# A change to a kernel

A Trainium2 kernel in Tile for eight cores. Each change is traced through the code before it is run; then its result is given, and at the end why.

## The reference

~~~python
import numpy as np
import jax
import jax.numpy as jnp
def _softmax(x, axis=-1):
    return jax.nn.softmax(x, axis=axis)
def _gelu(x):
    return jax.nn.gelu(x, approximate=True)
def _silu(x):
    return jax.nn.silu(x)
def _sigmoid(x):
    return jax.nn.sigmoid(x)
def _layernorm(x, axis=-1, eps=1e-05):
    m = jnp.mean(x, axis=axis, keepdims=True)
    v = jnp.var(x, axis=axis, keepdims=True)
    return (x - m) / jnp.sqrt(v + eps)
def _scatter_add(tgt, idx, src, axis=0):
    return tgt.at[idx].add(src)
def _segment_sum(src, seg, n):
    return jax.ops.segment_sum(src, seg, n)
kernel_name = 'mk_macaron_d1_jaxref_r4_4761e6'
def setup_float32(seed: int=0):
    np.random.seed(seed)
    _w = jnp.asarray
    def _L0_attn_setup():
        import jax, jax.numpy as jnp
        import numpy as np
        H = 256
        B_SZ = 4
        L = 512
        key = jax.random.key(0)
        ks = jax.random.split(key, 7)
        s_in = 1.0 / np.sqrt(H)
        x = jax.random.normal(ks[0], (B_SZ, L, H), dtype=jnp.float32)
        W_proj = jax.random.uniform(ks[1], (4 * H, H), minval=-s_in, maxval=s_in, dtype=jnp.float32)
        W_delta = jax.random.uniform(ks[2], (H, H), minval=-s_in, maxval=s_in, dtype=jnp.float32)
        b_delta = jax.random.uniform(ks[3], (H,), minval=-s_in, maxval=s_in, dtype=jnp.float32)
        A = 0.02 * jax.random.normal(ks[4], (1, 1, H), dtype=jnp.float32)
        Bp = 0.02 * jax.random.normal(ks[5], (1, H, 1), dtype=jnp.float32)
        D = jnp.ones((1,), dtype=jnp.float32)
        return {'x': x, 'W_proj': W_proj, 'A': A, 'Bp': Bp, 'D': D, 'W_delta': W_delta, 'b_delta': b_delta}
    _L0_attn_in = _L0_attn_setup()
    def _L0_ffn_setup():
        import math
        import jax, jax.numpy as jnp
        import numpy as np
        CAPACITY_FACTOR = 1.25
        key = jax.random.key(0)
        ks = jax.random.split(key, 5)
        B, S, H, F, E = (4, 1024, 256, 256, 32)
        scale_in = 1.0 / math.sqrt(H)
        scale_mid = 1.0 / math.sqrt(F)
        return {'x': jax.random.normal(ks[0], (B, S, H), dtype=jnp.float32), 'w_router': jax.random.normal(ks[1], (H, E), dtype=jnp.float32) * scale_in, 'w_gate': jax.random.normal(ks[2], (E, H, F), dtype=jnp.float32) * scale_in, 'w_up': jax.random.normal(ks[3], (E, H, F), dtype=jnp.float32) * scale_in, 'w_down': jax.random.normal(ks[4], (E, F, H), dtype=jnp.float32) * scale_mid}
    _L0_ffn_in = _L0_ffn_setup()
    _d = {'L0_attn_x': _L0_attn_in['x'], 'L0_attn_W_proj': _L0_attn_in['W_proj'], 'L0_attn_A': _L0_attn_in['A'], 'L0_attn_Bp': _L0_attn_in['Bp'], 'L0_attn_D': _L0_attn_in['D'], 'L0_attn_W_delta': _L0_attn_in['W_delta'], 'L0_attn_b_delta': _L0_attn_in['b_delta'], 'L0_ffn_w_router': _L0_ffn_in['w_router'], 'L0_ffn_w_gate': _L0_ffn_in['w_gate'], 'L0_ffn_w_up': _L0_ffn_in['w_up'], 'L0_ffn_w_down': _L0_ffn_in['w_down']}
    _x0 = _d['L0_attn_x']
    _d['L0_attn_x'] = jax.random.normal(jax.random.fold_in(jax.random.key(0), 1), (8, 2048, 256), dtype=_x0.dtype)
    del _x0
    return _d
def reference_float32(L0_attn_x, L0_attn_W_proj, L0_attn_A, L0_attn_Bp, L0_attn_D, L0_attn_W_delta, L0_attn_b_delta, L0_ffn_w_router, L0_ffn_w_gate, L0_ffn_w_up, L0_ffn_w_down):
    def _L0_attn_ref(x, W_proj, A, Bp, D, W_delta, b_delta):
        import jax, jax.numpy as jnp
        import numpy as np
        H = 256
        B_SZ = 4
        L = 512
        h = x.shape[-1]
        proj = x @ W_proj.T
        delta, Bs, Cs, residual = jnp.split(proj, 4, axis=-1)
        delta = jax.nn.softplus(delta @ W_delta.T + b_delta)
        A1 = A[0, 0]
        B1 = Bp[0, :, 0]
        dA = jnp.exp(delta * A1) * B1
        dB = jnp.cumsum(delta * B1, axis=1)
        uC = jnp.sum(x * Cs, axis=1, keepdims=True)
        Csum = jnp.sum(Cs, axis=1, keepdims=True)
        y = dA * uC + dB * Csum
        return y + residual * D
    def _L0_ffn_ref(x, w_router, w_gate, w_up, w_down):
        import math
        import jax, jax.numpy as jnp
        import numpy as np
        CAPACITY_FACTOR = 1.25
        B, S, H = x.shape
        E = w_gate.shape[0]
        T = B * S
        C = int(math.ceil(CAPACITY_FACTOR * T / E))
        xt = x.reshape(T, H)
        logits = xt @ w_router
        probs = jax.nn.softmax(logits, axis=-1)
        top1 = jnp.argmax(probs, axis=-1)
        gate = jnp.take_along_axis(probs, top1[:, None], axis=1)[:, 0]
        onehot = jax.nn.one_hot(top1, E, dtype=jnp.int32)
        pos = jnp.cumsum(onehot, axis=0)[jnp.arange(T), top1] - 1
        accepted = pos < C
        slot = jnp.where(accepted, top1 * C + pos, E * C)
        buf = jnp.zeros((E * C + 1, H), dtype=x.dtype).at[slot].set(xt)
        buf = buf[:E * C].reshape(E, C, H)
        g = jnp.einsum('ech,ehf->ecf', buf, w_gate)
        u = jnp.einsum('ech,ehf->ecf', buf, w_up)
        y = jnp.einsum('ecf,efh->ech', jax.nn.silu(g) * u, w_down)
        out_tok = y.reshape(E * C, H)[jnp.clip(slot, 0, E * C - 1)]
        out_tok = jnp.where(accepted[:, None], out_tok * gate[:, None], 0.0)
        return (xt + out_tok).reshape(B, S, H)
    x = L0_attn_x
    x = x + 0.5 * _L0_ffn_ref(_layernorm(x, axis=-1), L0_ffn_w_router, L0_ffn_w_gate, L0_ffn_w_up, L0_ffn_w_down)
    x = x + _L0_attn_ref(_layernorm(x, axis=-1), L0_attn_W_proj, L0_attn_A, L0_attn_Bp, L0_attn_D, L0_attn_W_delta, L0_attn_b_delta)
    x = x + 0.5 * _L0_ffn_ref(_layernorm(x, axis=-1), L0_ffn_w_router, L0_ffn_w_gate, L0_ffn_w_up, L0_ffn_w_down)
    return x
_drawn_inputs = setup_float32
def setup_float32(seed=0):
    import zlib
    import numpy as np
    out = dict(_drawn_inputs(seed))
    spreads = {}
    factors = {}
    for name, (base, spread) in spreads.items():
        noise = np.random.default_rng([zlib.crc32(name.encode()), seed]).standard_normal(out[name].shape)
        drawn = base * np.exp(spread * noise) if base else spread * noise
        out[name] = jnp.asarray(drawn.astype(out[name].dtype))
    for name, factor in factors.items():
        out[name] = (out[name] * factor).astype(out[name].dtype)
    return out
def setup_inputs():
    return {k: jnp.asarray(v).astype(jnp.bfloat16) for k, v in setup_float32(0).items()}
def reference(**inputs):
    out = reference_float32(**{k: v.astype(jnp.float32) for k, v in inputs.items()})
    return jax.tree.map(lambda v: v.astype(jnp.bfloat16), out)
~~~

## The kernel

This version passes the check below. Parts that the changes do not touch are left out, as marked.

~~~python
import contextlib
import numpy as np
from concourse import mybir, bass
from concourse.libnrt import (
    PhysicalAddress,
    get_dma_mask_from_physical,
    logical_to_physical_core_id,
)
dt = mybir.dt
AF = mybir.ActivationFunctionType
ALU = mybir.AluOpType
AX = mybir.AxisListType
P, H, E, NT, L = 128, 256, 32, 16, 2048
NG, GT = 4, 4
CAP = 640
OV = 15
NB = 48
EPS = 1e-5
F32, BF, I32 = dt.float32, dt.bfloat16, dt.int32
# ... lines 20 to 22 left out
class K:
    pass
LNEXP = "natural_log_exp_and_others"
def load_consts(k):
    nc, cp = k.nc, k.cp
    ident = np.eye(P, dtype=np.float32)
    tri = np.triu(np.ones((P, P), np.float32), 1)
    rev = np.tile((E - np.arange(E)).astype(np.float32), (P, 1))
    pidx = np.arange(P, dtype=np.float32)[:, None]
    oio = np.tile(np.arange(OV, dtype=np.float32), (P, 1))
    eio = np.tile(np.arange(E, dtype=np.float32), (P, 1))
    packed = np.concatenate([ident, tri, rev, pidx, oio, eio], 1)
# ... lines 35 to 39 left out
    k.pidx = ct[:, 2 * P + E : 2 * P + E + 1]
    q = 2 * P + E + 1
    k.oio = ct[:, q : q + OV]
    k.eio = ct[:, q + OV : q + OV + E]
# ... lines 44 to 47 left out
    k.ones = cp.tile([P, 512], BF, name="ones")
    nc.vector.memset(k.ones[:], 1.0)
# ... lines 50 to 55 left out
    before = np.zeros((8, P, 8), np.float32)
# ... lines 57 to 59 left out
    k.before = cp.tile([P, 8], F32, name="before")
    pid = nc.sync.partition_id()
    nc.sync.dma_start(
        out=k.before[:],
        in_=btab[bass.ds(pid, 1), :, :].rearrange("a p r -> (a p) r"),
# ... lines 65 to 70 left out
def sp_dma(k, out, in_):
    d = k.nc.sync.dma_start(out=out, in_=in_)
    if k.sp_last is not None:
        after(k, d, k.sp_last)
    k.sp_last = d
def load_expert_weights(k, q):
    for e0 in (4 * q, 4 * q + 2):
        es = slice(e0, e0 + 2)
        for kk in range(2):
            rows = slice(kk * P, (kk + 1) * P)
            for s, name in ((2 * kk, "L0_ffn_w_gate"), (2 * kk + 1, "L0_ffn_w_up"), (4 + kk, "L0_ffn_w_down")):
                sp_dma(k, k.W[:, es, s, :], k.ins[name][es, rows, :].rearrange("e p f -> p e f"))
def load_blocks(k, f, q):
    xrows = f.xbuf[:, :].rearrange("(e r) h -> r e h", r=L)
    if q == 0:
        f.xbs = [k.sp.tile([P, 16, H], BF, name=n) for n in ("xlT", "dl")]
    sp_dma(k, f.xbs[q // 4][:, 4 * (q % 4) : 4 * (q % 4) + 4, :], xrows[0:P, 4 * q : 4 * q + 4, :])
def after(k, inst, prev):
    k.tc.add_manual_dep(
        inst.ins,
        prev.ins.name,
        mybir.DependencyInfo(mybir.DependencyClass.NoSync, mybir.DependencyReason.DATA),
        reason="phase order",
    )
def layernorm_group(k, src, g, dst, f=None):
    nc, sp = k.nc, k.sp
    st = sp.tile([P, GT, 6], F32, name="ln_st")
    mv = sp.tile([P, GT, 2], F32, name="ln_mv")
    for j in range(GT):
        nc.vector.bn_stats(st[:, j, :], src[:, g * GT + j, :])
# ... lines 101 to 103 left out
    if f is None:
        nc.vector.tensor_scalar(ve[:], mv[:, :, 1], EPS, None, ALU.add)
        k.pows.append(nc.gpsimd.tensor_tensor(rstd[:], ve[:], k.nhalf[:], ALU.pow))
    else:
        ln = nc.scalar.activation(ve[:], mv[:, :, 1], AF.Ln, bias=k.eps[:])
        if k.behind is not None:
            after(k, ln, k.behind)
        nc.scalar.activation(rstd[:], ve[:], AF.Exp, scale=-0.5)
    nb = sp.tile([P, GT], F32, name="ln_nb")
    nc.vector.scalar_tensor_tensor(nb[:], mv[:, :, 0], -1.0, rstd[:], ALU.mult, ALU.mult)
    for j in range(GT):
        if j:
            nc.scalar.activation(
                dst[:, g * GT + j, 0:H],
                src[:, g * GT + j, :],
                AF.Identity,
                bias=nb[:, j : j + 1],
                scale=rstd[:, j : j + 1],
            )
        else:
            nc.vector.tensor_scalar(
                dst[:, g * GT + j, 0:H],
                src[:, g * GT + j, :],
                rstd[:, j : j + 1],
                nb[:, j : j + 1],
                ALU.mult,
                ALU.add,
            )
    if f is not None:
        ts = slice(g * GT, (g + 1) * GT)
        nc.vector.tensor_scalar(f.hs[:, ts], rstd[:], 0.5, 1.0, ALU.mult, ALU.add)
        nc.vector.tensor_scalar(f.hb[:, ts], nb[:], 0.5, None, ALU.mult)
def transpose_group(k, src, g, dst):
    nc = k.nc
    tp = k.pp.tile([P, 2, GT, P], BF, name="pA")
    for kk in range(2):
        for j in range(GT):
            nc.tensor.transpose(tp[:, kk, j, :], src[:, g * GT + j, kk * P : (kk + 1) * P], k.ident[:])
    nc.scalar.copy(dst, tp[:].rearrange("p k j t -> p k (j t)"))
def ffn_front_group(k, f, g):
    nc, sp = k.nc, k.sp
    layernorm_group(k, f.src, g, f.xn, f)
    xnT = sp.tile([P, 2, GT * P], BF, name="xnT")
    transpose_group(k, f.xn, g, xnT[:])
    lg = k.pp.tile([P, GT, E], F32, name="pB")
    for j in range(GT):
        for kk in range(2):
            nc.tensor.matmul(
                lg[:, j, :], lhsT=xnT[:, kk, j * P : (j + 1) * P], rhs=k.wr[:, kk, :], start=kk == 0, stop=kk == 1
            )
    ts = slice(g * GT, (g + 1) * GT)
    mx = sp.tile([P, GT], F32, name="mx")
    nc.vector.tensor_reduce(mx[:], lg[:], AX.X, ALU.max)
    nc.vector.tensor_tensor(f.ds[:, ts, :], lg[:], mx[:].unsqueeze(2).to_broadcast([P, GT, E]), ALU.subtract)
    sc = sp.tile([P, GT, E], F32, name="sc")
    revb = k.rev.unsqueeze(1).to_broadcast([P, GT, E])
    nc.vector.scalar_tensor_tensor(sc[:], f.ds[:, ts, :], 0.0, revb, ALU.is_equal, ALU.mult)
    nc.vector.tensor_reduce(f.fi[:, ts], sc[:], AX.X, ALU.max)
    nc.vector.tensor_tensor(
        f.oh[:, ts, :], revb, f.fi[:, ts].unsqueeze(2).to_broadcast([P, GT, E]), ALU.is_equal
    )
    rk = k.pp.tile([P, GT, E], F32, name="pC")
    oh = f.oh
    t0 = g * GT
    nc.tensor.matmul(
        rk[:].rearrange("p j e -> p (j e)"),
        lhsT=k.ident[:],
        rhs=k.zero[:],
# ... lines 172 to 178 stand in the diff
            rhs=oh[:, t, :].unsqueeze(1).to_broadcast([P, GT, E]),
            start=False,
            stop=False,
            skip_group_check=True,
        )
    for j in range(1, GT):
        for jj in range(j):
            nc.tensor.matmul(
                rk[:, j, :],
                lhsT=k.ones[:, 0:P],
                rhs=oh[:, t0 + jj, :],
                start=False,
                stop=False,
                skip_group_check=True,
            )
    nc.tensor.matmul(
        rk[:].rearrange("p j e -> p (j e)"),
        lhsT=k.tri[:],
        rhs=oh[:, ts, :].rearrange("p j e -> p (j e)"),
        start=False,
        stop=True,
    )
    rs = sp.tile([P, GT, E], F32, name="rs")
    nc.vector.tensor_tensor(rs[:], rk[:], oh[:, ts, :], ALU.mult)
# ... lines 203 to 209 stand in the diff
            out_offset=bass.IndirectOffsetOnAxis(ap=f.ri[:, t0 + j : t0 + j + 1], axis=0),
            in_=f.xn[:, t0 + j, :],
            in_offset=None,
        )
        key = f"scatter{f.i}"
        k.tc.declare_no_dep(sc_i.ins, group=key, reason="each token has a row of its own")
        k.tc.add_to_no_dep_group(key, sc_i.ins)
def ffn_probs(k, f):
    nc, sp = k.nc, k.sp
    ex = sp.tile([P, NT, E], F32, name="sel")
    f.ex_last = nc.scalar.activation(ex[:], f.ds[:], AF.Exp)
    se = sp.tile([P, NT], F32, name="se")
    nc.vector.tensor_reduce(se[:], ex[:], AX.X, ALU.add)
    f.gt = sp.tile([P, NT], F32, name="gt")
# ... lines 224 to 238 stand in the diff
    nc, sp = k.nc, k.sp
    prv = sp.tile([P, 8, E], F32, name="prv")
    nc.vector.tensor_tensor(prv[:], f.every[:], k.before[:].unsqueeze(2).to_broadcast([P, 8, E]), ALU.mult)
    prior = sp.tile([P, E], F32, name="prior")
# ... lines 243 to 254 stand in the diff
    nc.vector.tensor_scalar(nb[:], c2[:], -float(f.skip), 0.0, ALU.add, ALU.max)
    cum = sp.tile([P, E], F32, name="cum")
    nc.vector.tensor_tensor_scan(cum[:], k.ones[:, 0:E], nb[:], 0.0, ALU.mult, ALU.add)
    bb = sp.tile([P, E], F32, name=f"bb{f.i}")
    nc.vector.tensor_tensor(bb[:], cum[:], nb[:], ALU.subtract)
    f.tot = sp.tile([P, 1], I32, name=f"tot{f.i}")
    nc.vector.tensor_copy(f.tot[:], cum[:, E - 1 : E])
    def col(name):
        return sp.tile([P, 1], F32, name=name)
    done, eo, bo, no = sp.tile([P, E], F32, name="done"), col("eo"), col("bo"), col("no")
    nc.vector.scalar_tensor_tensor(done[:], cum[:], k.pidx, k.ones[:, 0:E], ALU.is_le, ALU.mult, accum_out=eo[:])
# ... lines 266 to 272 stand in the diff
    nc.vector.scalar_tensor_tensor(vals[:, 0:1], eo[:], float(E), eo[:], ALU.is_lt, ALU.mult)
    nc.vector.scalar_tensor_tensor(vals[:, 1:2], eo[:], float(E), jo[:], ALU.is_lt, ALU.mult)
    lm = col("lm")
    nc.vector.scalar_tensor_tensor(lm[:], vals[:, 1:2], -float(P), no[:], ALU.mult, ALU.add)
    lm2 = col("lm2")
    nc.vector.tensor_scalar(lm2[:], lm[:], -1.0, 0.0, ALU.add, ALU.max)
    nc.vector.tensor_scalar(vals[:, 2:3], lm2[:], 127.0, None, ALU.min)
    dgv = sp.tile([P, 3, NB], BF, name="dgv")
    nc.vector.tensor_tensor(
        dgv[:],
        k.ident[:, 0:NB].unsqueeze(1).to_broadcast([P, 3, NB]),
        vals[:].unsqueeze(2).to_broadcast([P, 3, NB]),
        ALU.mult,
    )
    mp = k.pp.tile([P, 3, NB], F32, name="pB")
    nc.tensor.matmul(
        mp[:].rearrange("p a o -> p (a o)"),
        lhsT=k.ones[:, 0:P],
        rhs=dgv[:].rearrange("p a o -> p (a o)"),
        start=True,
        stop=True,
    )
# ... lines 295 to 301 stand in the diff
    nc.vector.scalar_tensor_tensor(f.orow[:], mp[:, 0, :], float(L), i2[:], ALU.mult, ALU.add)
    f.bb = bb
# ... lines 304 to 337 stand in the diff
    yos = [sp.tile([P, 16, H], BF, name=n) for n in ("cs", "xl")]
    for q in range(8):
        xb = f.xbs[q // 4][:, 4 * (q % 4) : 4 * (q % 4) + 4, :]
        yo = yos[q // 4][:, 4 * (q % 4) : 4 * (q % 4) + 4, :]
        for hf in range(2):
            e0 = 4 * q + 2 * hf
            tp = k.pp.tile([P, 2, 2, P], BF, name="pA")
            for b in range(2):
                for kk in range(2):
                    nc.tensor.transpose(tp[:, kk, b, :], xb[:, 2 * hf + b, kk * P : (kk + 1) * P], k.ident[:])
            xT = sp.tile([P, 2, 2, P], BF, name="xT")
            nc.vector.tensor_copy(xT[:], tp[:])
            gp = k.pp.tile([P, 2, 2, P], F32, name="pB")
            up = k.pp.tile([P, 2, 2, P], F32, name="pC")
            for dst, s in ((gp, 0), (up, 1)):
                for b in range(2):
                    for j in range(2):
                        for kk in range(2):
                            nc.tensor.matmul(
                                dst[:, b, j, :],
                                lhsT=W[:, e0 + b, 2 * kk + s, j * P : (j + 1) * P],
                                rhs=xT[:, kk, b, :],
# ... lines 360 to 362 left out
            si = sp.tile([P, 2, 2, P], BF, name="si")
            nc.scalar.activation(si[:], gp[:], AF.Silu)
            hT = sp.tile([P, 2, 2, P], BF, name="hT")
            nc.vector.tensor_tensor(hT[:], up[:], si[:], ALU.mult)
            yp = k.pp.tile([P, 2, H], F32, name="pD")
            for b in range(2):
                for j in range(2):
                    nc.tensor.matmul(
                        yp[:, b, :], lhsT=hT[:, b, j, :], rhs=W[:, e0 + b, 4 + j, :], start=j == 0, stop=j == 1
                    )
            ev = nc.scalar.copy(yo[:, 2 * hf : 2 * hf + 2, :], yp[:])
        nc.sync.dma_start(out=yrows[:, 4 * q : 4 * q + 4, :], in_=yo)
        if q % 2 == 1:
            ts = slice(q // 2 * GT, (q // 2 + 1) * GT)
            for t in range(ts.start, ts.stop):
                bs = nc.gpsimd.tensor_scalar(
                    f.base[:, t, :], f.src[:, t, :], f.hs[:, t : t + 1], f.hb[:, t : t + 1], ALU.mult, ALU.add
                )
                k.tc.add_manual_dep(
                    bs.ins,
                    ev.ins.name,
# ... lines 384 to 403 stand in the diff
            out_offset=None,
            in_=f.xbuf[:, :],
            in_offset=bass.IndirectOffsetOnAxis(ap=f.orow[:, o : o + 1], axis=0),
        )
    def first(o):
        tp = k.pp.tile([P, 2, P], BF, name="pA")
        for kk in range(2):
            nc.tensor.transpose(tp[:, kk, :], xb[o][:, kk * P : (kk + 1) * P], k.ident[:])
# ... lines 412 to 417 stand in the diff
                gu[:],
                lhsT=xT[o][:, kk, :],
                rhs=W[:, bass.ds(ev[o], 1), 2 * kk : 2 * kk + 2, :].rearrange("p a c f -> p (a c) f"),
                start=kk == 0,
                stop=kk == 1,
            )
        si = sp.tile([P, H], BF, name="si")
        nc.scalar.activation(si[:], gu[:, 0, :], AF.Silu)
        hh[o] = sp.tile([P, H], BF, name="hho")
        nc.vector.tensor_tensor(hh[o][:], gu[:, 1, :], si[:], ALU.mult)
    def third(o):
        tp2 = k.pp.tile([P, 2, P], BF, name="pC")
        for kk in range(2):
            nc.tensor.transpose(tp2[:, kk, :], hh[o][:, kk * P : (kk + 1) * P], k.ident[:])
        hT = sp.tile([P, 2, P], BF, name="hT")
        nc.scalar.copy(hT[:], tp2[:])
        yp = k.pp.tile([P, H], F32, name="pD")
        for j in range(2):
            nc.tensor.matmul(
                yp[:],
                lhsT=hT[:, j, :],
                rhs=W[:, bass.ds(ev[o], 1), 4 + j, :].rearrange("p a f -> p (a f)"),
# ... lines 440 to 449 stand in the diff
        head(o)
    for i in range(m + 2):
        if i < m:
            first(todo[i])
        if 0 <= i - 1 < m:
            second(todo[i - 1])
        if 0 <= i - 2 < m:
# ... lines 457 to 485 stand in the diff
    nc, sp, cp, ins = k.nc, k.sp, k.cp, k.ins
    wp = ins["L0_attn_W_proj"]
    wall = sp.tile([P, 6, H], BF, name="cs")
    for i, r0 in enumerate((0, 512, 768)):
        nc.scalar.dma_start(
            out=wall[:, 2 * i : 2 * i + 2, :], in_=wp[r0 : r0 + H, :].rearrange("(c p) h -> p c h", p=P)
        )
    wd = sp.tile([P, 2, H], BF, name="dl")
    nc.scalar.dma_start(out=wd[:], in_=ins["L0_attn_W_delta"].rearrange("(c p) h -> p c h", p=P))
    vecs = sp.tile([P, 3, 2], BF, name="vecs")
    with nc.allow_non_contiguous_dma(reason="256-element vectors"):
        nc.scalar.dma_start(out=vecs[:, 0, :], in_=ins["L0_attn_A"].rearrange("a b (c p) -> p (a b c)", p=P))
        nc.scalar.dma_start(out=vecs[:, 1, :], in_=ins["L0_attn_Bp"].rearrange("a (c p) b -> p (a b c)", p=P))
        nc.scalar.dma_start(out=vecs[:, 2, :], in_=ins["L0_attn_b_delta"].rearrange("(c p) -> p c", p=P))
        dv = sp.tile([P, 1], BF, name="dv")
        nc.scalar.dma_start(out=dv[:], in_=ins["L0_attn_D"][:].unsqueeze(0).to_broadcast([P, 1]))
    k.vec = cp.tile([P, 3, 2], F32, name="vec")
    nc.vector.tensor_copy(k.vec[:], vecs[:])
    dvf = sp.tile([P, 1], F32, name="dvf")
    nc.vector.tensor_copy(dvf[:], dv[:])
    def tr(src):
        tp = k.pp.tile([P, 2, H], BF, name="pA")
        for c in range(2):
            for kk in range(2):
                nc.tensor.transpose(tp[:, kk, c * P : (c + 1) * P], src[:, c, kk * P : (kk + 1) * P], k.ident[:])
        return tp
    tp = tr(wd)
    wdT = sp.tile([P, 2, H], BF, name="xlT")
    nc.vector.tensor_copy(wdT[:], tp[:])
    tp = tr(wall[:, 2:4, :])
    k.wcT = cp.tile([P, 2, H], BF, name="wcT")
    nc.vector.tensor_copy(k.wcT[:], tp[:])
    k.wc = cp.tile([P, 2, H], BF, name="wc")
    nc.vector.tensor_copy(k.wc[:], wall[:, 2:4, :])
    tp = tr(wall[:, 4:6, :])
    k.wrT = cp.tile([P, 2, H], BF, name="wrT")
    nc.vector.tensor_scalar(k.wrT[:], tp[:], dvf[:], None, ALU.mult)
    wf = k.pp.tile([P, 2, H], F32, name="pB")
# ... lines 524 to 528 left out
    k.wfT = cp.tile([P, 2, H], BF, name="wfT")
    nc.vector.tensor_copy(k.wfT[:], wf[:])
def attn_front_group(k, a, g):
    nc, sp = k.nc, k.sp
    layernorm_group(k, k.res, g, a.xl)
    transpose_group(k, a.xl, g, a.xlT[:, :, g * 512 : (g + 1) * 512])
    for c in range(2):
        for j in range(GT):
            t = g * GT + j
            nc.tensor.matmul(
                a.G[c][:, 0 : H + 1],
                lhsT=a.xl[:, t, c * P : (c + 1) * P],
                rhs=a.xl[:, t, 0 : H + 1],
                start=t == 0,
                stop=t == NT - 1,
            )
    for c in range(2):
        z = k.pp.tile([P, 512], F32, name="pB")
        for kk in range(2):
            nc.tensor.matmul(
                z[:],
                lhsT=k.wfT[:, kk, c * P : (c + 1) * P],
                rhs=a.xlT[:, kk, g * 512 : (g + 1) * 512],
# ... lines 552 to 554 left out
        part = sp.tile([P, 1], F32, name="dsum")
        a.softplus = nc.scalar.activation(
            a.dl[:, c, g * 512 : (g + 1) * 512],
            z[:],
            AF.Softplus,
            bias=k.vec[:, 2, c : c + 1],
            accum_out=part[:],
        )
        if g + 1 < NG:
# ... lines 564 to 566 left out
        if g == 0:
            a.last[c] = part[:]
        else:
            tot = sp.tile([P, 1], F32, name="dtot")
            nc.vector.tensor_tensor(tot[:], a.last[c], part[:], ALU.add)
            a.last[c] = tot[:]
def attn_scan(k, a, g, c):
    k.nc.vector.tensor_tensor_scan(
        a.cs[:, c, g * 512 : (g + 1) * 512],
        k.ones[:, 0:512],
        a.dl[:, c, g * 512 : (g + 1) * 512],
        0.0 if g == 0 else (a.last if g + 1 < NG else a.end)[c],
        ALU.mult,
        ALU.add,
    )
def attn_middle(k, a):
    nc, sp = k.nc, k.sp
    a.ex = sp.tile([P, 2, L], BF, name="x")
    pre = nc.scalar.preload_act_table_set(LNEXP)
    after(k, pre, a.softplus)
    for lo, hi in ((0, 512), (512, 1024), (1024, L)):
        for c in range(2):
            k.behind = nc.scalar.activation(
                a.ex[:, c, lo:hi], a.dl[:, c, lo:hi], AF.Exp, scale=k.vec[:, 0, c : c + 1]
            )
            after(k, k.behind, pre)
    s = sp.tile([P, 2], F32, name="ssum")
    uc = sp.tile([P, 2], F32, name="uc")
    junk = sp.tile([P, H], F32, name="prv")
    for c in range(2):
        nc.vector.tensor_copy(s[:, c : c + 1], a.G[c][:, H : H + 1])
    for c in range(2):
        nc.vector.scalar_tensor_tensor(
            junk[:], a.G[c][:, 0:H], 1.0, k.wc[:, c, :], ALU.mult, ALU.mult, accum_out=uc[:, c : c + 1]
# ... lines 601 to 603 left out
    nc.vector.tensor_tensor(sh[:, 1, :], s[:], sh[:, 0, :], ALU.subtract)
    cp_ = k.pp.tile([P, 2], F32, name="pD")
# ... lines 606 to 615 left out
    sc = sp.tile([P, 2, 2], F32, name="scal")
    nc.vector.tensor_tensor(sc[:, 0, :], uc[:], k.vec[:, 1, :], ALU.mult)
    nc.vector.tensor_tensor(sc[:, 1, :], cp_[:], k.vec[:, 1, :], ALU.mult)
    a.dg = sp.tile([P, 2, 2, P], BF, name="dg")
    for w in range(2):
        for c in range(2):
            nc.vector.tensor_scalar(a.dg[:, w, c, :], k.identf, sc[:, w, c : c + 1], None, ALU.mult)
    for c in range(2):
        attn_scan(k, a, NG - 1, c)
def attn_out_tile(k, a, t):
    nc = k.nc
    o = k.pp.tile([P, H], F32, name="pD")
    cols = slice(t * P, (t + 1) * P)
    nc.tensor.matmul(o[:], lhsT=a.xlT[:, 0, cols], rhs=k.wrT[:, 0, :], start=True, stop=False)
    for c in range(2):
        hc = slice(c * P, (c + 1) * P)
        for w, src in enumerate((a.ex, a.cs)):
            nc.tensor.matmul(
                o[:, hc], lhsT=src[:, c, cols], rhs=a.dg[:, w, c, :], start=False, stop=False, skip_group_check=True
            )
    nc.tensor.matmul(
# ... lines 637 to 643 stand in the diff
        first = arm.logical - me
# ... lines 645 to 667 stand in the diff
    f.xn = sp.tile([P, NT, H], BF, name="xn")
    f.ds = sp.tile([P, NT, E], F32, name="ds")
    f.oh = sp.tile([P, NT, E], BF, name="oh")
    f.fi = sp.tile([P, NT], F32, name="fi")
    f.rank = sp.tile([P, NT], F32, name="rank")
    f.ri = sp.tile([P, NT], I32, name=f"ri{i}")
# ... lines 674 to 679 stand in the diff
    k = K()
    k.nc, k.tc, k.ins = nc, tc, ins
    out = outs[0]
    with (
        tc.sbuf_pool(name="const", bufs=1) as cp,
# ... lines 685 to 691 stand in the diff
            rot = {
                "xb", "yo", "xT", "si", "hT", "xbo", "xTo", "sio", "hho", "hTo", "yoo", "yg",
                "ln_st", "ln_nb", "ln_hs", "ln_hb", "ln_mv", "ln_ve", "ln_rstd", "mx", "sc", "rs", "row", "ri",
            }
            seen = 0
            def tile(self, shape, dtype, name):
                if name in ("dsum", "dtot"):
                    SP.seen += 1
                    name = f"{name}{SP.seen}"
                return (sp2 if name in self.rot else sp1).tile(shape, dtype, name=name)
        k.cp, k.sp, k.pp, k.yg, k.yo4 = cp, SP(), pp, yg, yo4
        k.sp_last = None
        x = sp1.tile([P, NT, H], BF, name="x")
        xsrc = ins["L0_attn_x"][0].rearrange("(t p) h -> p t h", p=P)
        for g in range(NG):
            sp_dma(k, x[:, g * GT : (g + 1) * GT, :], xsrc[:, g * GT : (g + 1) * GT, :])
        k.xbuf = nc.dram_tensor("xbuf", [E * L, H], BF)
        k.ybuf = nc.dram_tensor("ybuf", [(E + OV) * P, H], BF)
        nc.scalar.preload_act_table_set(LNEXP)
        load_consts(k)
        zt = sp1.tile([P, 8, H], BF, name="xl")
        nc.vector.memset(zt[:], 0.0)
        for q in range(4):
            sp_dma(k, k.xbuf[:, :].rearrange("(e r) h -> r e h", r=L)[0:P, 8 * q : 8 * q + 8, :], zt[:])
        k.W = cp.tile([P, E, 6, H], BF, name="W")
# ... lines 717 to 723 stand in the diff
        for q in range(5):
            load_expert_weights(k, q)
        for q in range(4):
            load_blocks(k, f1, q)
        for q in range(5, 8):
            load_expert_weights(k, q)
            if q < 7:
# ... lines 731 to 743 stand in the diff
        a.xlT = sp1.tile([P, 2, L], BF, name="xlT")
        a.dl = sp1.tile([P, 2, L], BF, name="dl")
        a.cs = sp1.tile([P, 2, L], BF, name="cs")
        a.last, a.end = [None, None], [None, None]
        a.G = [k.pp.tile([P, 512], F32, name="pC") for _ in range(2)]
        for g in range(NG):
            if g == 0:
# ... lines 751 to 785 stand in the diff
~~~

## The check

Each version is built for the chip and then run in the instruction-level simulator with its race detector on. The run must end, and the outputs must be finite and agree with the reference within bounds. A version can fail by a data race, a semaphore race, a deadlock, NaN or inf, wrong values, a read of memory that it has not written, or a refusal by the build. The simulator fills memory that was never written with NaN and refuses most reads of bytes that still belong to an earlier tile. Tile gives a tile its slot at its first write; tiles of one tag take their slots in the order in which the code first writes them, while other ready work may be reordered; a deadlock over slots is found when the kernel is built.

## Change 1, to the kernel above

~~~diff
--- before.py
+++ after.py
@@ -172,7 +172,7 @@
         start=True,
         stop=False,
     )
-    for t in range(t0):
+    for t in range(f.part(g), t0):
         nc.tensor.matmul(
             rk[:],
             lhsT=k.ones[:, 0:P],
@@ -203,7 +203,7 @@
     nc.vector.tensor_reduce(f.rank[:, ts], rs[:], AX.X, ALU.add)
     row = sp.tile([P, GT], F32, name="row")
     nc.vector.scalar_tensor_tensor(row[:], f.fi[:, ts], -float(L), f.rank[:, ts], ALU.mult, ALU.add)
-    nc.vector.tensor_scalar(f.ri[:, ts], row[:], float(E * L), None, ALU.add)
+    nc.vector.tensor_scalar(f.ri[:, ts], row[:], float(E * L + f.part(g) * P), None, ALU.add)
     for j in range(GT):
         sc_i = nc.gpsimd.indirect_dma_start(
             out=f.xbuf[:, :],
@@ -224,15 +224,25 @@
     nc.vector.reciprocal(f.gt[:], se[:])
 def ffn_counts(k, f):
     nc, sp = k.nc, k.sp
-    cnt = sp.tile([P, E], F32, name="cnt")
-    cps = k.pp.tile([P, E], F32, name="pB")
-    for t in range(NT):
-        nc.tensor.matmul(cps[:], lhsT=k.ones[:, 0:P], rhs=f.oh[:, t, :], start=t == 0, stop=t == NT - 1)
-    nc.vector.tensor_copy(cnt[:], cps[:])
-    f.cnt = cnt
+    np_ = len(f.parts)
+    f.cnt = sp.tile([P, np_, E], F32, name=f"cnt{f.i}")
+    cps = k.pp.tile([P, np_, E], F32, name="pB")
+    for i, p in enumerate(f.parts):
+        for t in range(p.t0, p.t1):
+            nc.tensor.matmul(
+                cps[:, i, :], lhsT=k.ones[:, 0:P], rhs=f.oh[:, t, :], start=t == p.t0, stop=t == p.t1 - 1
+            )
+    nc.vector.tensor_copy(f.cnt[:], cps[:])
+    for i, p in enumerate(f.parts):
+        p.cnt = f.cnt[:, i, :]
+    tot = f.cnt[:, 0, :]
+    if np_ > 1:
+        both = sp.tile([P, E], F32, name="cntsum")
+        nc.vector.tensor_tensor(both[:], f.cnt[:, 0, :], f.cnt[:, 1, :], ALU.add)
+        tot = both[:]
     every = sp.tile([P, 8, E], F32, name="every")
     with k.tc.collective(replica_groups=[list(range(8))], shared_outs=[every[:]], sems=1) as cc:
-        inc = cc.remote_dma_broadcast_einops(every[:], cnt[:], remote_sem=cc.sems[0], repeat="R p e -> S p R e")
+        inc = cc.remote_dma_broadcast_einops(every[:], tot, remote_sem=cc.sems[0], repeat="R p e -> S p R e")
         cc.wait_inc(cc.sems[0], inc, acquire=[every[:]])
     f.every = every
 def ffn_accept(k, f):
@@ -243,12 +253,15 @@
     nc.vector.tensor_reduce(prior[:], prv[:].rearrange("p r e -> p e r"), AX.X, ALU.add)
     room = sp.tile([P, E], F32, name="room")
     nc.vector.tensor_scalar(room[:], prior[:], -1.0, float(CAP), ALU.mult, ALU.add)
-    f.na = sp.tile([P, E], F32, name=f"na{f.i}")
-    nc.vector.scalar_tensor_tensor(f.na[:], room[:], 0.0, f.cnt[:], ALU.max, ALU.min)
+    for i, p in enumerate(f.parts):
+        if i:
+            nc.vector.tensor_tensor(room[:], room[:], f.parts[i - 1].cnt, ALU.subtract)
+        p.na = sp.tile([P, E], F32, name=f"na{p.i}")
+        nc.vector.scalar_tensor_tensor(p.na[:], room[:], 0.0, p.cnt, ALU.max, ALU.min)
 def ffn_map(k, f, na):
     nc, sp = k.nc, k.sp
     c1 = sp.tile([P, E], I32, name="c1")
-    nc.vector.tensor_scalar(c1[:], na[:], 127.0, None, ALU.add)
+    nc.vector.tensor_scalar(c1[:], na, 127.0, None, ALU.add)
     c2 = sp.tile([P, E], I32, name="c2")
     nc.vector.tensor_scalar(c2[:], c1[:], 7, None, ALU.arith_shift_right)
     nb = sp.tile([P, E], F32, name="nb")
@@ -266,7 +279,7 @@
     dm = sp.tile([P, E], F32, name="dm")
     nc.vector.scalar_tensor_tensor(dm[:], done[:], 1.0, nb[:], ALU.mult, ALU.mult, accum_out=bo[:])
     dn = sp.tile([P, E], F32, name="dn")
-    nc.vector.scalar_tensor_tensor(dn[:], k.eio, eo[:], na[:], ALU.is_equal, ALU.mult, accum_out=no[:])
+    nc.vector.scalar_tensor_tensor(dn[:], k.eio, eo[:], na, ALU.is_equal, ALU.mult, accum_out=no[:])
     jo = col("jo")
     nc.vector.tensor_scalar(jo[:], k.pidx, bo[:], float(f.skip), ALU.subtract, ALU.add)
     vals = sp.tile([P, 3], F32, name="vals")
@@ -295,7 +308,7 @@
     f.oe = sp.tile([P, NB], I32, name=f"oe{f.i}")
     nc.vector.tensor_copy(f.oe[:], mp[:, 0, :])
     i1 = sp.tile([P, NB], F32, name="i1")
-    nc.vector.tensor_scalar(i1[:], mp[:, 2, :], k.pidx, None, ALU.min)
+    nc.vector.tensor_scalar(i1[:], mp[:, 2, :], k.pidx, float(f.t0 * P), ALU.min, ALU.add)
     i2 = sp.tile([P, NB], F32, name="i2")
     nc.vector.scalar_tensor_tensor(i2[:], mp[:, 1, :], float(P), i1[:], ALU.mult, ALU.add)
     f.orow = sp.tile([P, NB], I32, name=f"orow{f.i}")
@@ -304,34 +317,34 @@
 def ffn_slot_tiles(k, f):
     f.slot = k.sp.tile([P, NT], I32, name=f"slot{f.i}")
     f.gate = k.sp.tile([P, NT], F32, name=f"gate{f.i}")
-def ffn_slots(k, f):
-    nc, sp = k.nc, k.sp
-    ohf = f.oh
+def ffn_slots(k, f, p):
+    nc, sp = k.nc, k.sp
+    ts = slice(p.t0, p.t1)
+    n = p.t1 - p.t0
     def pick(v, name):
         sel = sp.tile([P, NT, E], F32, name="sel")
-        nc.vector.tensor_tensor(sel[:], ohf[:], v[:].unsqueeze(1).to_broadcast([P, NT, E]), ALU.mult)
+        nc.vector.tensor_tensor(sel[:, ts, :], f.oh[:, ts, :], v[:].unsqueeze(1).to_broadcast([P, n, E]), ALU.mult)
         o = sp.tile([P, NT], F32, name=name)
-        nc.vector.tensor_reduce(o[:], sel[:], AX.X, ALU.add)
-        return o
-    nt = pick(f.na, "nt")
-    ob = pick(f.bb, "ob")
-    acc = sp.tile([P, NT], F32, name="acc")
-    nc.vector.tensor_tensor(acc[:], f.rank[:], nt[:], ALU.is_lt)
-    b = sp.tile([P, NT], F32, name="sb")
-    nc.vector.tensor_scalar(b[:], ob[:], float(P), float(P * (E - 1) * f.skip), ALU.mult, ALU.add)
+        nc.vector.tensor_reduce(o[:, ts], sel[:, ts, :], AX.X, ALU.add)
+        return o[:, ts]
+    nt = pick(p.na, "nt")
+    ob = pick(p.bb, "ob")
+    acc = sp.tile([P, NT], F32, name="acc")[:, ts]
+    nc.vector.tensor_tensor(acc, f.rank[:, ts], nt, ALU.is_lt)
+    b = sp.tile([P, NT], F32, name="sb")[:, ts]
+    nc.vector.tensor_scalar(b, ob, float(P), float(P * (E - 1) * f.skip), ALU.mult, ALU.add)
     if f.skip:
-        first = sp.tile([P, NT], F32, name="first")
-        nc.vector.tensor_scalar(first[:], f.rank[:], float(P), None, ALU.is_lt)
-        a = sp.tile([P, NT], F32, name="sa")
-        nc.vector.tensor_scalar(a[:], f.fi[:], -float(P), float(P * E), ALU.mult, ALU.add)
-        d = sp.tile([P, NT], F32, name="sd")
-        nc.vector.tensor_tensor(d[:], a[:], b[:], ALU.subtract)
-        nc.vector.tensor_tensor(d[:], d[:], first[:], ALU.mult)
-        nc.vector.tensor_tensor(b[:], d[:], b[:], ALU.add)
-    nc.vector.tensor_tensor(b[:], b[:], f.rank[:], ALU.add)
-    nc.vector.tensor_tensor(f.slot[:], b[:], acc[:], ALU.mult)
-    gt = f.gt
-    nc.vector.scalar_tensor_tensor(f.gate[:], acc[:], 0.5, gt[:], ALU.mult, ALU.mult)
+        first = sp.tile([P, NT], F32, name="first")[:, ts]
+        nc.vector.tensor_scalar(first, f.rank[:, ts], float(P), None, ALU.is_lt)
+        a = sp.tile([P, NT], F32, name="sa")[:, ts]
+        nc.vector.tensor_scalar(a, f.fi[:, ts], -float(P), float(P * E), ALU.mult, ALU.add)
+        d = sp.tile([P, NT], F32, name="sd")[:, ts]
+        nc.vector.tensor_tensor(d, a, b, ALU.subtract)
+        nc.vector.tensor_tensor(d, d, first, ALU.mult)
+        nc.vector.tensor_tensor(b, d, b, ALU.add)
+    nc.vector.tensor_tensor(b, b, f.rank[:, ts], ALU.add)
+    nc.vector.tensor_tensor(f.slot[:, ts], b, acc, ALU.mult)
+    nc.vector.scalar_tensor_tensor(f.gate[:, ts], acc, 0.5, f.gt[:, ts], ALU.mult, ALU.mult)
 def ffn_experts(k, f):
     nc, sp, W = k.nc, k.sp, k.W
     yrows = f.ybuf[:, :].rearrange("(b p) h -> p b h", p=P)
@@ -384,20 +397,21 @@
                     mybir.DependencyInfo(mybir.DependencyClass.NoSync, mybir.DependencyReason.DATA),
                     reason="phase order",
                 )
+def blocks_total(k, f):
+    return k.nc.values_load(f.tot[0:1, 0:1], min_val=0, max_val=f.most)
 def ffn_blocks(k, f, few, more, also=None):
-    n = k.nc.values_load(f.tot[0:1, 0:1], min_val=0, max_val=E + OV)
+    n = f.n
     with k.tc.If(n > few) as cmp:
         blocks_unit(k, f, range(0, more), also)
         with k.tc.If(n > more):
-            blocks_unit(k, f, range(more, OV if f.skip else E + OV))
+            blocks_unit(k, f, range(more, f.most))
     if few:
         with cmp.Else():
             blocks_unit(k, f, range(0, few), also)
 def blocks_unit(k, f, todo, also=None):
     nc, sp, W = k.nc, k.sp, k.W
-    ev, xb, xT, hh = {}, {}, {}, {}
+    ev, xb, xT, hh, y4 = {}, {}, {}, {}, {}
     def head(o):
-        ev[o] = nc.tensor.value_load(f.oe[0:1, o : o + 1], min_val=0, max_val=E - 1)
         xb[o] = k.yg.tile([P, H], BF, name="yg")
         nc.gpsimd.indirect_dma_start(
             out=xb[o][:],
@@ -412,6 +426,7 @@
         xT[o] = sp.tile([P, 2, P], BF, name="xT")
         nc.vector.tensor_copy(xT[o][:], tp[:])
     def second(o):
+        ev[o] = nc.tensor.value_load(f.oe[0:1, o : o + 1], min_val=0, max_val=E - 1)
         gu = k.pp.tile([P, 2, H], F32, name="pB")
         for kk in range(2):
             nc.tensor.matmul(
@@ -440,10 +455,20 @@
                 start=j == 0,
                 stop=j == 1,
             )
-        yo = k.yo4.tile([P, H], BF, name="yo4")
-        nc.vector.tensor_copy(yo[:], yp[:])
-        row = (E * f.skip + o) * P
-        (nc.gpsimd if f.skip else nc.sync).dma_start(out=f.ybuf[row : row + P, :], in_=yo[:])
+        if f.four:
+            if o % 4 == 0:
+                y4[o // 4] = k.yo4.tile([P, 4, H], BF, name="yo4")
+            nc.vector.tensor_copy(y4[o // 4][:, o % 4, :], yp[:])
+        else:
+            yo = k.yo4.tile([P, 4, H], BF, name="yo4")
+            nc.vector.tensor_copy(yo[:, 0, :], yp[:])
+            row = (E * f.skip + o) * P
+            nc.gpsimd.dma_start(out=f.ybuf[row : row + P, :], in_=yo[:, 0, :])
+    def store(o):
+        q = o // 4
+        nc.scalar.dma_start(
+            out=f.ybuf[4 * q * P : 4 * (q + 1) * P, :].rearrange("(b p) h -> p b h", p=P), in_=y4[q][:]
+        )
     todo = list(todo)
     m, ahead = len(todo), 6
     for o in todo[:ahead]:
@@ -457,29 +482,33 @@
             third(todo[i - 2])
         if i + ahead < m:
             head(todo[i + ahead])
+        if f.four and i >= 3 and todo[i - 3] % 4 == 3:
+            store(todo[i - 3])
         if i == 2 and also is not None:
             also()
+    if f.four:
+        store(todo[m - 1])
 def ffn_gather_group(k, f, g):
     f.yg = getattr(f, "yg", {})
+    ybuf = f.ybuf if len(f.parts) == 1 else f.parts[g // 2].ybuf
     for t in range(g * GT, (g + 1) * GT):
         f.yg[t] = k.yg.tile([P, H], BF, name="yg")
         ld = k.nc.gpsimd.indirect_dma_start(
             out=f.yg[t][:],
             out_offset=None,
-            in_=f.ybuf[:, :],
+            in_=ybuf[:, :],
             in_offset=bass.IndirectOffsetOnAxis(ap=f.slot[:, t : t + 1], axis=0),
         )
         if f.skip and g > 1:
             after(k, ld, k.pows[g - 2])
-def ffn_combine_group(k, f, g, dst, make_base):
-    nc = k.nc
+def ffn_base_tile(k, f, t, dst):
+    k.f3base = k.nc.scalar.activation(
+        dst, f.src[:, t, :], AF.Identity, bias=f.hb[:, t : t + 1], scale=f.hs[:, t : t + 1]
+    )
+    return k.f3base
+def ffn_combine_group(k, f, g, dst):
     for t in range(g * GT, (g + 1) * GT):
-        if make_base:
-            bs = nc.scalar.activation(
-                f.base[:, t, :], f.src[:, t, :], AF.Identity, bias=f.hb[:, t : t + 1], scale=f.hs[:, t : t + 1]
-            )
-            after(k, bs, f.ex_last)
-        nc.vector.scalar_tensor_tensor(
+        k.nc.vector.scalar_tensor_tensor(
             dst(t), f.yg[t][:], f.gate[:, t : t + 1], f.base[:, t, :], ALU.mult, ALU.add
         )
 def attn_weights(k):
@@ -637,7 +666,7 @@
         o[:], lhsT=a.xlT[:, 1, cols], rhs=k.wrT[:, 1, :], start=False, stop=True
     )
     nc.vector.tensor_tensor(k.res[:, t, :], o[:], k.res[:, t, :], ALU.add)
-def send_group(k, cc, g, ot, gath):
+def send_groups(k, cc, groups, ot, place, first_time):
     tc = k.tc
     for arm in tc.SwitchCoreId([ET.Pool], n=256):
         me = arm.logical % 8
@@ -645,23 +674,31 @@
         phys = [logical_to_physical_core_id(first + r, arm.node_id_4, trn_type="TRN2") for r in range(8)]
         masks = [get_dma_mask_from_physical(phys[r], phys[0]) for r in range(8)]
         if me == 0:
-            if g == 0:
+            if first_time:
                 cc.wait_entry_barrier(synchronizes=k.shared)
-            for r in range(1, 8):
-                cc.wait_inc(cc.sems[7 * g + r - 1], popcount(masks[r]), acquire=[gath[r - 1][:, :]])
+            for g in groups:
+                for r in range(1, 8):
+                    cc.wait_inc(cc.sems[7 * g + r - 1], popcount(masks[r]), acquire=[place[g, r]])
         else:
             pa = PhysicalAddress.from_phys(phys[0])
-            cc.remote_dma(
-                out_ap=gath[me - 1][:, :].rearrange("(t p) h -> p t h", p=P),
-                in_ap=ot[:, g * GT : (g + 1) * GT, :],
-                remote_sem=cc.sems[7 * g + me - 1],
-                pid=pa.pnc,
-                routing_id=pa.rid,
-                dma_engine_mask=masks[me],
-            )
+            for g in groups:
+                cc.remote_dma(
+                    out_ap=place[g, me],
+                    in_ap=ot[:, g * GT : (g + 1) * GT, :],
+                    remote_sem=cc.sems[7 * g + me - 1],
+                    pid=pa.pnc,
+                    routing_id=pa.rid,
+                    dma_engine_mask=masks[me],
+                )
+def store_group(k, out, g, ot, place, queues):
+    nc = k.nc
+    rows = slice(g * GT * P, (g + 1) * GT * P)
+    for r in range(8):
+        src = place[g, r] if r else ot[:, g * GT : (g + 1) * GT, :]
+        queues[r // 4 % len(queues)].dma_start(out=out[r, rows, :].rearrange("(t p) h -> p t h", p=P), in_=src)
 def popcount(m):
     return bin(m).count("1")
-def make_ffn(k, i, skip, src, base):
+def make_ffn(k, i, skip, src, base, np_):
     f = K()
     nc, sp = k.nc, k.sp
     f.i, f.skip, f.src, f.base = i, skip, src, base
@@ -674,6 +711,17 @@
     f.hs = sp.tile([P, NT], F32, name="hs")
     f.hb = sp.tile([P, NT], F32, name="hb")
     f.xbuf, f.ybuf = k.xbuf, k.ybuf
+    nt = NT // np_
+    f.part = lambda g: g * GT // nt * nt
+    f.parts = []
+    for j in range(np_):
+        p = K()
+        p.i, p.skip, p.four, p.t0, p.t1 = f"{i}{j}", skip, not skip and j == 0, j * nt, (j + 1) * nt
+        p.most = OV if skip else E + nt * P // P
+        p.xbuf, p.ybuf = k.xbuf, k.ybuf
+        if j:
+            p.ybuf = nc.dram_tensor(f"ybuf{j}", [p.most * P, H], BF)
+        f.parts.append(p)
     return f
 def kernel(tc, ins, outs):
     nc = tc.nc
@@ -685,7 +733,7 @@
         tc.sbuf_pool(name="work", bufs=1) as sp1,
         tc.sbuf_pool(name="rot", bufs=2) as sp2,
         tc.sbuf_pool(name="gathered", bufs=8) as yg,
-        tc.sbuf_pool(name="results", bufs=8) as yo4,
+        tc.sbuf_pool(name="results", bufs=2) as yo4,
         tc.tile_pool(name="psum", bufs=2, space=bass.MemoryType.PSUM) as pp,
     ):
         class SP:
@@ -717,7 +765,8 @@
         k.res = sp1.tile([P, NT, H], F32, name="res")
         k.behind = None
         k.pows = []
-        f1 = make_ffn(k, 1, 1, x, k.res)
+        f1 = make_ffn(k, 1, 1, x, k.res, 1)
+        (f1p,) = f1.parts
         for g in range(NG):
             ffn_front_group(k, f1, g)
         attn_weights(k)
@@ -731,13 +780,14 @@
                 load_blocks(k, f1, 2 * q - 6)
                 load_blocks(k, f1, 2 * q - 5)
         ffn_counts(k, f1)
-        ffn_map(k, f1, f1.cnt)
-        ffn_blocks(k, f1, 0, 4)
+        ffn_map(k, f1p, f1p.cnt)
+        f1p.n = blocks_total(k, f1p)
+        ffn_blocks(k, f1p, 0, 4)
         ffn_probs(k, f1)
         ffn_experts(k, f1)
         ffn_accept(k, f1)
         ffn_slot_tiles(k, f1)
-        ffn_slots(k, f1)
+        ffn_slots(k, f1, f1p)
         a = K()
         a.xl = sp1.tile([P, NT, H + 2], BF, name="xl")
         nc.vector.memset(a.xl[:, :, H : H + 2], 1.0)
@@ -751,35 +801,59 @@
                 ffn_gather_group(k, f1, 0)
             if g + 1 < NG:
                 ffn_gather_group(k, f1, g + 1)
-            ffn_combine_group(k, f1, g, lambda t: k.res[:, t, :], False)
+            ffn_combine_group(k, f1, g, lambda t: k.res[:, t, :])
             attn_front_group(k, a, g)
         attn_middle(k, a)
-        f3 = make_ffn(k, 3, 0, k.res, k.res)
+        f3 = make_ffn(k, 3, 0, k.res, k.res, 2)
+        fa, fb = f3.parts
+        ot = sp1.tile([P, NT, H], BF, name="xl")
         for g in range(NG):
             for j in range(GT):
                 attn_out_tile(k, a, g * GT + j)
             ffn_front_group(k, f3, g)
         ffn_counts(k, f3)
         ffn_probs(k, f3)
+        for t in range(fb.t0, fb.t1):
+            ffn_base_tile(k, f3, t, ot[:, t, :])
         ffn_accept(k, f3)
-        ffn_map(k, f3, f3.na)
+        ffn_map(k, fb, fb.na[:])
+        ffn_map(k, fa, fa.na[:])
+        for t in range(fa.t0, fa.t1):
+            ffn_base_tile(k, f3, t, f3.base[:, t, :])
         ffn_slot_tiles(k, f3)
-        ffn_blocks(k, f3, 8, 16, lambda: ffn_slots(k, f3))
-        ot = sp1.tile([P, NT, H], BF, name="xl")
-        gath = [[nc.dram_tensor(f"gath{g}_{r}", [GT * P, H], BF) for r in range(1, 8)] for g in range(NG)]
-        k.shared = [t[:, :] for row in gath for t in row]
+        fb.n = blocks_total(k, fb)
+        fa.n = blocks_total(k, fa)
         pid = nc.partition_id()
-        with tc.collective(replica_groups=[list(range(8))], shared_outs=k.shared, sems=7 * NG) as cc:
+        early = [sp1.tile([P, 4, GT, H], BF, name=n) for n in ("x", "xlT", "cs", "dl")]
+        late = nc.dram_tensor("gath", [12, P, GT, H], BF)
+        place = {}
+        for i in range(4 * 7):
+            g, r = 3 - i // 7, 1 + i % 7
+            place[g, r] = early[i // 4][:, i % 4, :, :] if i < 16 else late[i - 16]
+        k.shared = [t[:] for t in early] + [late[:, :, :, :]]
+        def emit(t):
+            return ot[:, t, :]
+        with tc.collective(
+            replica_groups=[list(range(8))], shared_outs=k.shared, sems=28, stream="result"
+        ) as cc:
+            with tc.If(fb.n > 0):
+                blocks_unit(k, fb, range(0, 4), lambda: ffn_slots(k, f3, fb))
+                with tc.If(fb.n > 4):
+                    blocks_unit(k, fb, range(4, fb.most))
+                for g in (2, 3):
+                    ffn_gather_group(k, f3, g)
+                    for t in range(g * GT, (g + 1) * GT):
+                        ffn_base_tile(k, f3, t, f3.base[:, t, :])
+                    ffn_combine_group(k, f3, g, emit)
+            send_groups(k, cc, (3, 2), ot, place, True)
+            with tc.If(pid == 0):
+                for g in (3, 2):
+                    store_group(k, out, g, ot, place, [nc.sync])
+            ffn_blocks(k, fa, 8, 16, lambda: ffn_slots(k, f3, fa))
             ffn_gather_group(k, f3, 0)
-            for g in range(NG):
-                if g + 1 < NG:
-                    ffn_gather_group(k, f3, g + 1)
-                ffn_combine_group(k, f3, g, lambda t: ot[:, t, :], True)
-                send_group(k, cc, g, ot, gath[g])
-                rows = slice(g * GT * P, (g + 1) * GT * P)
+            ffn_gather_group(k, f3, 1)
+            for g in (0, 1):
+                ffn_combine_group(k, f3, g, emit)
+                send_groups(k, cc, (g,), ot, place, False)
                 with tc.If(pid == 0):
-                    nc.sync.dma_start(
-                        out=out[0, rows, :].rearrange("(t p) h -> p t h", p=P), in_=ot[:, g * GT : (g + 1) * GT, :]
-                    )
-                    for r in range(1, 8):
-                        (nc.sync if r < 4 else nc.scalar).dma_start(out=out[r, rows, :], in_=gath[g][r - 1][:, :])
+                    store_group(k, out, g, ot, place, [nc.sync, nc.scalar])
~~~

### Trace

1. Hunks in order.
- Rank matmuls start at `f.part(g)`, and `f.ri` gains `f.part(g) * P` (xbuf rows).
- `ffn_counts`: counts per part in one PSUM tile "pB", new tiles `cnt{i}` and `cntsum`.
- `ffn_accept`: `p.na` per part. `ffn_map`: `i1` gains `t0*P`.
- `ffn_slots`: column slices per part.
- `blocks_total`: register load split off. `ev` load moves into `second`. `yo4` becomes [P,4,H] with bufs 2. New `store` on the scalar queue.
- Gather chooses `parts[g // 2].ybuf`. `ffn_base_tile` replaces `make_base`.
- `send_groups`, `store_group`: sems 7g+r-1, places in SBUF (tags x, xlT, cs, dl) and DRAM `gath`.
- `make_ffn`: parts, `ybuf1`. Main: f3 in two halves, fb first and under `If(fb.n > 0)`.

2. Ranks. With np_=2, nt=8: `g * GT // nt * nt` gives 0, 0, 8, 8. At g=2 the range(8, 8) is empty, so rank restarts; at g=3 it sums tiles 8..11. For f1, nt=16 gives 0 always. Rows: `-L*fi + rank + E*L + 1024` with fi=E-e gives e*2048+1024+rank, and rank is at most 1023, so the last row is e*2048+2047. Parts never share a row.

3. Counts in one bank: does the second `start` spoil the first group? The Trainium skill's PSUM page says the first matmul of a group clears bits of the bank, not data. Group 0 has ended at t=7 before group 1 starts at t=8, so its sums stay. `tot` is the view for f1 and the sum `both` for f3, and the broadcast sends [P,E] either way.

4. Acceptance. Part a: min(max(room,0),cnt_a). Part b: room minus cnt_a, then the same. This equals prior+cnt_a+rank < 640, the reference's position test. `room` is rewritten after `na` of part a has read it, an order Tile tracks.

5. Names. `ffn_map(k, f1p, f1p.cnt)` needs skip, t0, i: all set in `make_ffn`; `p.cnt` is set in `ffn_counts`. It sets `tot`, `bb`, `oe`, `orow` on the part, and `ffn_slots` reads `p.bb`, `p.na`, both tiles, so `v[:]` holds. `f1p.n` precedes `ffn_blocks`. `ev[o]` is set in `second`, read there and later in `third`.

6. Stores for `four` (only fa). range(0,8): third(3) runs at i=5, store(3) at i=6, block 7 by the final `store(todo[m-1])`. range(0,16): stores at i=6, 10, 14 and the end. range(16,40): starts at 16%4=0 and ends at 39. Can two buffers deadlock? y4[2] is first written by third(8) at i=10; y4[0] was stored at i=6. That order closes it. Row 4q*P to 4(q+1)*P reaches 40*128, under 47*128.

7. Slots. fa: `also` is called in both branches of `ffn_blocks`, at i==2 with m of 16 or 8, so columns 0..7 are always written. fb: written and read within the same If, m=4 so i reaches 5. Rejected tokens take slot 0, whose row block 0 has written, with gate 0.

8. If fb.n == 0, what do groups 2 and 3 send? `ffn_base_tile(k, f3, t, ot[:, t, :])` wrote base into ot for t=8..15 beforehand, which is the right result for all-rejected tokens. In the If, `res` becomes base in place and combine overwrites ot. fa's base is made once in place, for t=0..7, after the front groups read res.

9. Tail blocks: which row does a block past `tot` gather? There eo=32, so vals 0 and 1 are 0; no matches no expert, so no=0; lm2=max(-1,0)=0; i1=min(0,pidx)+t0*P. For fa that is row 0, zeroed at start. For fb it is row 1024 of expert 0. The zero fill covers only `[0:P` of each expert, and f1's ranks on a spread routing hardly pass 100. So row 1024 is written only if some token of tiles 8..15 on that core picks expert 0. With fb.n of, say, 5, blocks 5..39 would read NaN-filled DRAM. This is a real hole, if fb.n > 0 with expert 0 empty.

10. Does the data reach it? After attention, y contains dB*Csum: softplus near 0.7, B1 near 0.02, Csum near sqrt(2048/3)=26, so the signal grows about 0.36 per token and is some 370 at t=1024, against noise near 1. The normalised direction is nearly fixed per sequence, so one expert takes almost all late tokens. fa's tiles then already hold perhaps 800 or more tokens of that expert, more than 640, so room minus cnt_a is negative and na of fb is 0. fb.n is then 0 and the If is skipped. The exception is a near tie: the running mean of delta wanders near 1%, so on one core in some 25 the winner may change late, sending fb tokens to an expert with room. Over eight cores that is a minority chance.

11. Places. i=0..15 fill early: group 3, group 2, and r=1,2 of group 1; i=16..27 give late[0..11]. Each early tile is 4*4*256*2 = 8192 bytes, as the old tag tenants. Slots x, xlT, cs, dl: last readers are the matmuls of `attn_out_tile`, traced earlier. Can a peer write into core 0's SBUF before those finish? They are named in `shared_outs`, and core 0 calls `wait_entry_barrier(synchronizes=k.shared)`. How the sender waits for readiness is inside `remote_dma`, not printed; the verdict does not rest on guessing a fault there. ot's tag xl: 8192 bytes under the earlier 8256, after a.xl's readers.

12. Semaphores: 7g+r-1 covers 0..27, one each, one `remote_dma` per semaphore, one wait. Core 0's Pool waits for groups 3, 2 before fa's gathers; peers need only readiness, so no cycle shows. On core 0 the second and third calls skip `wait_entry_barrier`, which the first call already passed.

13. Pools. yg has 8 slots: fb gathers four then combines; fa gathers groups 0 and 1, eight tiles, freed by combine in order. yo4 stays 8*512 = 2*2048 = 4096 bytes; the added tiles are small. New operand `tensor_scalar(i1, mp, k.pidx, 1024.0, min, add)` mixes a pointer and an immediate, which the VectorE scalar-operand rules allow, with one PSUM input.

14. Weighing. The riskiest access is fb's tail gather at row 1024 of expert 0; it needs fb.n > 0, and the capacity arithmetic of step 10 makes that unlikely but not excluded. If met it shows as NaN on the way. The new SBUF places are closed by the collective's barrier. Everything else closes. Forecast: a pass is likelier.

Verdict before the run: it passes the check (chance of passing: 66 in 100).

### Result

The version produced NaN or inf.

~~~text
concourse.bass_interp.WorkerFailure: Worker process crashed during simulation: 2 (exit code 1)
Worker 2 raised bass_rust.NonfiniteError: xbuf has 32768 nan elements, 100% of the runs that the gather moves
~~~

## Trying a fix

Step 9 found this fault: `32768` in the message is P*H, 128 copies of row `f.t0 * P` = 1024 of `xbuf`, all NaN. Worker 2 took the branch that step 10 thought unlikely. That row needs a defined value, as row 0 has; zeroing it keeps the split intact.

~~~diff
--- before.py
+++ after.py
@@ -762,4 +762,5 @@
         for q in range(4):
             sp_dma(k, k.xbuf[:, :].rearrange("(e r) h -> r e h", r=L)[0:P, 8 * q : 8 * q + 8, :], zt[:])
+        sp_dma(k, k.xbuf[L // 2 : L // 2 + P, :], zt[:, 0, :])
         k.W = cp.tile([P, E, 6, H], BF, name="W")
         k.res = sp1.tile([P, NT, H], F32, name="res")
~~~

`L // 2` is 1024, so every tail gather of `fb` reads zeros or a finite token that a scatter put there later. Tile orders the scatters after the fill, and `zt` gains one more reader before tag "xl" passes on; no tile or semaphore is added. The tail results are never selected by a slot. The risk is a second fault in the parts the run had not reached: the places in SBUF and the sends. A pass is likelier. Chance of passing: 77 in 100.

The patched version passed the check.

The run confirms that defining row 1024 ends the NaN and that no later fault stops the check; it does not test the fill alone on other routings, and the patched version was not run on a chip. The patch cures the read and gives up nothing of the split. It adds one DMA over rows 1024 to 1151, though the tail reads just the first. `fa` and `f1p` have `t0` of 0 and need no mend.

## Why change 1 failed

The rule, from the check, is that memory never written holds NaN. Before the change, `i1` had no offset, so a tail block read row 0 of expert 0, which the zero fill defines. `float(f.t0 * P)` moved `fb`'s tail out of that fill.

On a chip only the checker objects: tail results go to `ybuf1` rows that no slot selects, since accepted slots lie inside real blocks and rejected ones use slot 0 (not run).

The trace in hindsight. Step 10 dismissed the hole of step 9 with an estimate of the data: "fb.n is then 0 and the If is skipped." It assumed that on nearly every core the late tokens go to one expert that is full before tile 8. One accepted late token on one core is enough where no token has been scattered to row 1024 of expert 0, and worker 2 had at least one. Its own figure of one core in 25 gives over eight cores roughly a quarter, before counting minority tokens. Nothing in the printed code bounds `fb.n` to 0; the `If` and the 4-block minimum exist because it may be positive.

Step 9's condition, `fb.n > 0` with expert 0 empty, was right except for an `fb.n` of exactly 4, where only the four real blocks run and there is no tail. Its example was `fb.n` of 5; a count of 1 already sends blocks 1 to 3 to that row.

Step 11 is wrong about `dl`: of the tiles in these four slots `attn_out_tile` reads `a.xlT`, `a.ex` and `a.cs` only, and the last readers of `a.dl` are the Exp activations and `attn_scan`, which the code writes earlier. The failure does not turn on it.

Step 12 is wrong that "Core 0's Pool waits for groups 3, 2": `cc.wait_inc` by default holds no engine, and later accesses to the `place` buffers wait.

To carry over. When an offset is added to gather rows, work out the row of a padding block that runs past the real count, and find who writes it. Do not close an unwritten read with an estimate of routing data when one token on one core can open its branch.
